# A change to a kernel

A Trainium2 kernel in raw Bass. Each change is traced through the code before it is run; then its result is given, and at the end why.

## The inputs

From the reference program:

~~~python
kernel_name = 'mk_pixart_seq_d2_seqx_r4_8d52cf'
~~~

The reference program's inputs, by name, type and shape:

~~~text
x: float32 [2, 1024, 256]
ctx_1024: float32 [2, 154, 256]
cond_1024: float32 [2, 256]
L0_xcond_Wq: float32 [256, 256]
L0_xcond_bq: float32 [256]
L0_xcond_Wkv: float32 [256, 512]
L0_xcond_bkv: float32 [512]
L0_xcond_Wp: float32 [256, 256]
L0_xcond_bp: float32 [256]
L0_xcond_Wss_q: float32 [256, 512]
L0_xcond_bss_q: float32 [512]
L0_xcond_Wss_kv: float32 [256, 512]
L0_xcond_bss_kv: float32 [512]
L1_xcond_ln_gamma: float32 [256]
L1_xcond_ln_beta: float32 [256]
L1_xcond_Wq: float32 [256, 256]
L1_xcond_Wk: float32 [256, 256]
L1_xcond_Wv: float32 [256, 256]
L1_xcond_router_W: float32 [768, 3]
L1_xcond_router_b: float32 [3]
L1_xcond_e_w1: float32 [3, 768, 512]
L1_xcond_e_b1: float32 [3, 512]
L1_xcond_e_w2: float32 [3, 512, 256]
L1_xcond_e_b2: float32 [3, 256]
L1_xcond_gate_w1: float32 [768, 256]
L1_xcond_gate_b1: float32 [256]
L1_xcond_gate_w2: float32 [256, 256]
L1_xcond_gate_b2: float32 [256]
L1_xcond_out_w: float32 [256, 256]
L1_xcond_out_b: float32 [256]
~~~

## The kernel

This version passes the check below. Parts that the changes do not touch are left out, as marked.

~~~python
from contextlib import ExitStack
import numpy as np
import concourse.bass as bass
from concourse import mybir
F32 = mybir.dt.float32
F32R = mybir.dt.float32r
I32 = mybir.dt.int32
ALU = mybir.AluOpType
ACT = mybir.ActivationFunctionType
AXX = mybir.AxisListType.X
P = 128
B, LQ, D = 2, 1024, 256
LK = 154
NH, DH = 16, 16
KC = D // P
CT = 512
NC = B * LQ // CT
CPB = NC // B
TJ = CT // P
GH = 4
NG = NH // GH
NU = NG + 1
GR = NC * NG
KP = 160
KT = LK - P
E, RH = 3, 512
HB = E * RH // P
GB = D // P
M1 = HB + GB
W1N = M1 * P
SC1 = LK + E
EPS = 1e-5
TAIL3 = 96
PAIR = ((slice(0, 64), slice(64, 128)), (slice(64, 128), slice(0, 64)))
# ... lines 35 to 41 stand in the diff
    _at += _w
SMW = _at
SHAPES = {
# ... lines 45 to 52 left out
def build(nc, dram, out):
    ctx = ExitStack()
    with ctx:
        def sem(name):
            return ctx.enter_context(nc.semaphore(name))
        def sb(name, shape, dt=F32, where=ctx):
            return where.enter_context(nc.sbuf_tensor(name, list(shape), dt))
        pair = ctx.enter_context(nc.psum_tensor("pair", [P, 2, 512], F32))
        bank = [ctx.enter_context(nc.psum_tensor(f"bank{i}", [P, 512], F32)) for i in range(6)]
# ... lines 62 to 74 stand in the diff
        ctxt = sb("ctx_sb", (P, 3, D), F32, pre0)
# ... lines 76 to 81 stand in the diff
        raw.close()
        w2l = sb("w2l", (P, HB, D), F32R)
        b2 = sb("b2", (P, E, D))
        ab1 = sb("ab1", (P, M1, B))
        kq = sb("kq", (P, KC, B, SC1))
        vf = sb("vf", (P, KC, B, KP))
        vt = sb("vt", (P, KC, B, 32))
        mr = sb("mr", (P, B, E, LK))
        cr = sb("cr", (P, B, E))
# ... lines 91 to 95 left out
        def sm(name, i=0, n=1):
            return small[:, SM[name][0] + i:SM[name][0] + i + n]
        ops = ExitStack()
        ctxT = sb("ctxT_sb", (P, KC, B, KP), F32, ops)
        pw = sb("pw", (P, 3, KC, D), F32, ops)
        pk = sb("pk", (P, KC, B, KP), F32, ops)
        outb = sb("outb_sb", (P, D), F32, ops)
# ... lines 103 to 111 left out
        sb("place", (P, KC, W1N))
        l0 = ExitStack()
        KRW, KKW = GH * LK, GH * P
        keys_ = sb("keys", (P, B, NG, KRW + KKW + 2 * P), F32R, l0)
        kr, kk = keys_[:, :, :, 0:KRW], keys_[:, :, :, KRW:KRW + KKW]
        kt = keys_[:, :, :, KRW + KKW:KRW + KKW + 2 * P].rearrange("p b g (s n) -> p b g s n", s=2)
        bp = sb("bp_sb", (P, D), F32, l0)
        wp = sb("wp_sb", (P, KC, D), F32, l0)
        wqh = sb("wqh", (P, KC, NG, P), F32R, l0)
        wql = sb("wql", (P, KC, NG, P), F32R, l0)
        ssc = sb("ssc", (P, 8, B), F32, l0)
        vmain = sb("vmain", (P, B, NH, 32), F32, l0)
        vtail = sb("vtail", (P, B, NG, P), F32, l0)
# ... lines 125 to 130 left out
        warm = sb("warm", (P, 1), F32, l0)
        csilu = sb("csilu", (P, KC, B), F32, l0)
# ... lines 133 to 150 stand in the diff
        mh, ml, mt = m_[:, :, 0, :], m_[:, :, 1, :], m_[0:TAIL3, :, 2, :]
        gw2 = sb("gw2_sb", (P, KC, D), F32, l1)
# ... lines 153 to 177 left out
        l1.close()
# ... lines 179 to 194 stand in the diff
        pj_d, qh_r, ql_r = sem("proj_done"), sem("qh_ready"), sem("ql_ready")
        s1_d, mx_d, nm_d = sem("rowscores_done"), sem("max_done"), sem("shift_added")
        st_d, ex_d, av_d, u_r = sem("keyscores_done"), sem("exp_done"), sem("av_done"), sem("u_ready")
        uz_d, z_r, zt_d, zt_r = sem("uz_done"), sem("z_ready"), sem("zt_done"), sem("zt_ready")
        wp_d, xb_r, x1_r = sem("wp_done"), sem("xb_ready"), sem("x1_ready")
        m_mm, mt_r, m_h, m_l = sem("m_mm"), sem("tail_keys_copied"), sem("m_hi"), sem("m_lo")
        l_r, l_t, nf_r, nh_r, nl_r = sem("l_ready"), sem("l_taken"), sem("nxf_ready"), sem("nxh_ready"), sem("nxl_ready")
        sc_d, nm1_r, e1_d, pn_r, w_t = sem("sc_done"), sem("nmx_ready"), sem("e1_done"), sem("pn_ready"), sem("w_taken")
        wh_r, w_r, lg_r, le_r, pr_r = sem("wh_ready"), sem("w_ready"), sem("lg_ready"), sem("le_ready"), sem("pr_ready")
        h_mm, h_r, g_mm, gz_r, th_r = sem("h_mm"), sem("h_ready"), sem("g_mm"), sem("gz_ready"), sem("th_ready")
        w2_r, hh_r, hl_r = sem("w2_split"), sem("hidden_hi"), sem("hidden_lo")
        y_mm, y_r, f_r, o_r = sem("y_mm"), sem("y_used"), sem("delta_ready"), sem("out_ready")
# ... lines 207 to 228 stand in the diff
                fill = [()] * 6
                first = list(front1(0))
                if c > 0 and gi < 2:
                    fill = [(s,) for t in (0, 1) for s in tile_steps(TJ * (c - 1) + 2 * gi + t)]
# ... lines 233 to 248 left out
                for i in () if c and gi < 2 else (2, 5) if gi == 2 else (0, 2, 4, 5) if c == 0 or gi == 3 and prep < len(PREP) - 6 else (0, 2, 5):
                    if i == (5 if gi == 2 else 2) and c >= CPB:
                        fill[i] += (("m", 2 * (c - CPB) + gi - 2), ("m_taken", 2 * (c - CPB) + gi - 2))
# ... lines 252 to 257 stand in the diff
                order += [fill[5]]
# ... lines 259 to 307 left out
        def l1_steps():
# ... lines 309 to 335 left out
            yield from products(NC - 1, HB - 1)
# ... lines 337 to 342 stand in the diff
            return [B_F[0][:, :], B_F[1][:, :]] if c else B_S
# ... lines 344 to 346 left out
        def walk(steps, parts):
            for s in steps:
                if s[0] in parts:
                    parts[s[0]](*s[1:])
        block = ctx.enter_context(nc.Block())
        @block.sync
        def _(sp):
# ... lines 354 to 366 stand in the diff
                if n == 1:
                    sp.wait_ge(prep_r, len(OPS))
# ... lines 369 to 385 left out
        def _(pool):
            count = [0]
            def link(ins):
                count[0] += 1
# ... lines 390 to 414 stand in the diff
                for j in (2 * half, 2 * half + 1):
                    n = TJ * c + j
                    pool.wait_ge(ln_r, n + 1)
                    g_.tensor_tensor(x[:, n, :], x[:, n, :], bp[:], ALU.add).then_inc(xb_r, 1)
# ... lines 419 to 432 left out
            def piece(i):
                o = slice(256 * i, 256 * i + 256)
                pool.wait_ge(ld_b[i], 16)
                g_.tensor_copy(w1h[:, :, o], stage[1][:]).then_inc(w1_r, 1)
                pool.wait_ge(w1_r, 2 * i + 1)
                g_.tensor_tensor(w1l[:, :, o], stage[1][:], w1h[:, :, o], ALU.subtract).then_inc(w1_r, 1)
                if i + 1 < NW1:
# ... lines 440 to 447 stand in the diff
            pool.wait_ge(m_h, m_hi(MTAIL))
# ... lines 449 to 454 left out
            def final(n):
                pool.wait_ge(f_r, n + 1)
                g_.tensor_tensor(x[:, n, :], x[:, n, :], acc[:, n % TJ, :], ALU.add).then_inc(o_r, 1)
            walk(l1_steps(), {"hsplit": hsplit, "final": final, "ln_stats": lambda c: newton(NC + c)})
        @block.scalar
        def _(act):
            def load(dst, name):
# ... lines 462 to 486 stand in the diff
                if c:
                    act.wait_ge(xl_r, 2 * (c - 1) + half + 1)
                o = 2 * P * half
# ... lines 490 to 515 stand in the diff
                act.wait_ge(pj_d, g + 1)
                if g == 0:
                    act.wait_ge(xq_0, 2)
                if g >= 2:
                    act.wait_ge(st_d, (GH + 1) * (g - 1))
                for s_, (r, low) in enumerate(PAIR):
                    A(xq[r, g % 2, s_, :], B_P[g % 2][r, :], ACT.Identity,
                      bias=small[r, SM["bq"][0] + g % NG:SM["bq"][0] + g % NG + 1]).then_inc(qh_r, 1)
            def keys(g, k):
                n = (GH + 1) * g + k
                act.wait_ge(st_d, n + 1)
# ... lines 527 to 540 stand in the diff
            def ztr(n):
# ... lines 542 to 581 left out
            def hidden(c, m):
# ... lines 583 to 588 left out
                else:
# ... lines 590 to 592 left out
                    dst = hid[:, q % 2, :]
                A(dst, B_H[n % 2][:, :], ACT.Silu, bias=ab1[:, m, c // CPB:c // CPB + 1]).then_inc(h_r, 1)
            def gate(n):
                act.wait_ge(gz_r, n + 1)
                if n >= TJ:
# ... lines 598 to 604 stand in the diff
        def _(dve):
            V = nc.vector
            count = [0]
            def link(ins):
                count[0] += 1
                ins.then_inc(dch, 1)
                dve.wait_ge(dch, count[0])
            def stats(tiles):
# ... lines 613 to 643 left out
            def xsplit(c, half):
                o = slice(2 * P * half, 2 * P * half + 2 * P)
                dve.wait_ge(xf_r, KC * (2 * c + half + 1))
                if c:
                    dve.wait_ge(pj_d, NG * c)
# ... lines 649 to 654 stand in the diff
            rsqrt(TJ, 3)
# ... lines 656 to 658 left out
            def adaln(half):
                dve.wait_ge(ss_mm, 2 - half)
                for i in (4 * half, 4 * half + 2):
                    ins = V.scalar_tensor_tensor(ssc[:, i:i + 2, :], SS_BANK[half][:, B * i:B * (i + 2)].rearrange("p (m b) -> p m b", b=B),
                                                 1.0 if i % 4 == 0 else 0.0, sm("bss", i, 2).unsqueeze(2).broadcast_to([P, 2, B]),
# ... lines 664 to 728 stand in the diff
                stats([(j, x[:, TJ * c + j, :]) for j in (2 * half, 2 * half + 1)])
            def chunk_rsqrt(c):
                guess().then_inc(rg_r, 1)
            def rows(g, q):
# ... lines 733 to 747 left out
            def uz(n):
# ... lines 749 to 753 left out
                V.tensor_tensor(z[:, n % 2, :].rearrange("p (h d) -> p h d", h=NH), heads[:, :, 0:DH],
                                rz[:].unsqueeze(2).broadcast_to([P, NH, DH]), ALU.mult).then_inc(z_r, 1)
            def wproj(n):
                dve.wait_ge(wp_d, n + 1)
                dve.wait_ge(xb_r, n + 1)
# ... lines 759 to 766 stand in the diff
                elif t[0] == "anchor_t":
                    m0 = 4 * t[1]
                    w = min(4, M1 - m0)
                    ins = V.tensor_tensor(ab1[:, m0:m0 + w, :], src[:, 0:32 * w].rearrange("p (m c) -> p m c", m=w)[:, :, 0:B],
                                          sm("b1", m0, w).unsqueeze(2).broadcast_to([P, w, B]), ALU.add)
# ... lines 772 to 786 stand in the diff
                    w = 2 - t[1]
                    dve.wait_ge(ld["outb"], 16)
                    ins = V.tensor_tensor(b2[:, 2 * t[1]:2 * t[1] + w, :], src[:, 0:w * D].rearrange("p (e n) -> p e n", e=w),
                                          outb[:].unsqueeze(1).broadcast_to([P, w, D]), ALU.add)
                else:
                    ins = V.tensor_tensor(cr[:], src[:, 0:B * E].rearrange("p (b e) -> p b e", b=B),
                                          sm("rb", 0, E).unsqueeze(1).broadcast_to([P, B, E]), ALU.add)
                ins.then_inc(prep_r, 1)
# ... lines 795 to 903 left out
            def final(n):
                c, j = divmod(n, TJ)
                dve.wait_ge(y_r, TJ * (E * c + E - 1) + j + 1)
                dve.wait_ge(th_r, n + 1)
                V.scalar_tensor_tensor(acc[:, j, :], th[:, j, :], 1.0, acc[:, j, :], ALU.add, ALU.mult).then_inc(f_r, 1)
# ... lines 909 to 915 stand in the diff
        @block.tensor
        def _(pe):
            mm = nc.tensor.matmul
            def same(column):
                return column.broadcast_to([P, P])
            def passes(dst, terms, first=True, last=True, free=False):
                for i, (a, b_) in enumerate(terms):
                    ins = mm(dst, a, b_, start=first and i == 0, stop=last and i == len(terms) - 1,
                             skip_group_check=free)
                return ins
# ... lines 926 to 935 stand in the diff
                w = P if t < 2 else 64
# ... lines 937 to 944 left out
            def xt(c, half):
                bank_ = ln_bank(c, half)
                if (c, half) != (0, 1):
                    take_tok(xf_r, KC * (2 * c + half + 1))
                for j in (2 * half, 2 * half + 1):
                    pe.wait_ge(ln_r, TJ * c + j + 1)
                    for k in range(KC):
                        ins = nc.tensor.transpose(bank_[:, 2 * P * k + P * (j % 2):2 * P * k + P * (j % 2) + P],
                                                  lnt[:, j, P * k:P * k + P], ident[:])
# ... lines 954 to 986 stand in the diff
                terms = [(wqh[:, k, gi, :], xh[:, k, :]), (wqh[:, k, gi, :], xl[:, k, :]), (wql[:, k, gi, :], xh[:, k, :])]
# ... lines 988 to 990 left out
            def rows(g, q):
# ... lines 992 to 999 stand in the diff
                    pe.wait_ge(mx_d, n)
# ... lines 1001 to 1004 left out
            def shift(g):
# ... lines 1006 to 1011 left out
            def keys(g, k):
# ... lines 1013 to 1038 stand in the diff
                for j in range(GH):
                    pe.wait_ge(ex_d, (GH + 1) * g + j + 1)
# ... lines 1041 to 1072 left out
            def prep(n):
# ... lines 1074 to 1088 left out
                elif t[0] == "w2":
                    pe.wait_ge(ld_a[4 + t[1]], 16)
                    pe.wait_ge(ld["outw"], 16)
# ... lines 1092 to 1097 stand in the diff
                    pe.wait_ge(ld["pwk" if t[0] == "pk" else "pwv"], 16)
                    ins = passes(bk_[:, 0:B * KP], [(w[:, k, P * t[1]:P * t[1] + P], ctxT[:, k].rearrange("p b n -> p (b n)"))
# ... lines 1100 to 1190 left out
            def part(c, m):
# ... lines 1192 to 1196 left out
                for j in range(TJ):
                    if r == 0 and q and j % 2 == 0:
                        pe.wait_ge(y_r, TJ * (E * c + e - 1) + j + 2)
                    hi, lo = hs[:, q % 3, 0, P * j:P * j + P], hs[:, q % 3, 1, P * j:P * j + P]
                    ins = passes(y_tile(j), [(hi, w2h[:, m, :]), (lo, w2h[:, m, :]), (hi, w2l[:, m, :])],
                                 first=r == 0 and j % 2 == 0, last=r == 3, free=True)
# ... lines 1203 to 1209 stand in the diff
def laid_out(v):
# ... lines 1211 to 1213 left out
    x, ctx_, cond = f("x"), f("ctx_1024"), f("cond_1024")
    zeros = lambda *s: np.zeros(s, x.dtype)
# ... lines 1216 to 1223 left out
    bk, low, one = cols(twice(bkv[None, :D])[0]), (p % 32 >= DH)[:, None], (p % 32 == DH)[:, None]
    a["small"] = np.concatenate([np.asarray(v, dtype=np.float32) for v in (
# ... lines 1226 to 1243 stand in the diff
    a["ctxT"] = cT
    a["wss"] = chunks(np.concatenate([f("L0_xcond_Wss_q"), f("L0_xcond_Wss_kv")], axis=1)).reshape(P, KC, 8, P)
# ... lines 1246 to 1260 left out
    dram = {n: nc.dram_tensor(f"in_{n}", s, F32, kind="ExternalInput").ap() for n, s in SHAPES.items()}
# ... lines 1262 to 1265 left out
~~~

## The check

Each version is built for the chip and then run in the instruction-level simulator with its race detector on. The run must end, and the outputs must be finite and agree with the reference within bounds. A version can fail by a data race, a semaphore race, a deadlock, NaN or inf, wrong values, a read of memory that it has not written, or a refusal by the build. The simulator fills memory that was never written with NaN and refuses most reads of bytes that still belong to an earlier tile. The race detector takes semaphore waits and drains, with what follows from them, as order. Queue order serves between TensorE's matmuls and transposes, except in the row-tile case below; on another engine it does not order a compute instruction's write after an earlier compute instruction's read, whatever the distance. It also counts as data races, when nothing orders them, two engines on one PSUM bank and 32-partition quadrant, reads included; two matmuls from different row tiles of one tiling mode into one bank and quadrant; and two Pool instructions in which different Q7 cores both read or both write the same 16 partitions, the cores being counted from each operand's start partition. A wait on an engine's compute instruction covers its earlier compute instructions. Most reads of SBUF or PSUM bytes last written under another tensor's name are refused, padding included.

## Change 1, to the kernel above

~~~diff
--- before.py
+++ after.py
@@ -35,7 +35,7 @@
 SM = {}
 _at = 0
 for _n, _w in (("cond", KC * B), ("bss", 8), ("bq", NG), ("bk", NG), ("gamma", KC), ("beta", KC),
-               ("b1", M1), ("rb", E), ("bkl", NG), ("bkh", NG), ("m0", 1), ("m1", 1), ("m26", 1),
+               ("b1", M1), ("rb", E), ("bkl", NG), ("bkh", NG), ("m0", 1), ("m1", 1), ("mvt", GH),
                ("mrow", GH), ("mkey", 2), ("mtail", 2 * GH), ("rwn", KC * E),
                ("rwa", KC * E), ("rwe", KC * E), ("eb2", KC * E), ("cond4", KC * 32)):
     SM[_n] = (_at, _at + _w)
@@ -62,13 +62,16 @@
         B_S, B_P, B_ST, B_U, B_TOK = [pair[:, i, :] for i in range(2)], bank[0:2], bank[2:4], bank[4], bank[5]
         B_Y, B_G, B_SC, B_H, B_F = B_S, bank[0], bank[1], bank[2:4], bank[4:6]
         SS_BANK = [B_U, B_P[1]]
-        K_BANK = [B_ST[0], B_ST[1], B_P[0], B_P[1]]
-        V_BANK = [B_U, B_TOK, B_ST[0], B_ST[1]]
+        V_BANK = [B_U, B_TOK]
         M_BANK = [B_TOK] * 4 + [(B_H[0], B_H[1], B_G)[n % 3] for n in range(8)]
         x = sb("x_sb", (P, NC * TJ, D))
         small = sb("small_sb", (P, SMW))
         ident = sb("ident_sb", (P, P))
         negI = sb("negI", (P, P), F32R)
+        early = ExitStack()
+        zeros = sb("zeros", (P, 512), F32R, early)
+        kc1 = sb("kc1", (P, NG, 2, KP), F32R, early)
+        early.close()
         w1h = sb("w1h", (P, KC, W1N), F32R)
         w1l = sb("w1l", (P, KC, W1N), F32R)
         pre0 = ExitStack()
@@ -76,6 +79,7 @@
         vtf = sb("vtf", (P, D), F32, pre0)
         bv = sb("bv_sb", (P, D), F32, pre0)
         xkv = sb("xkv", (P, KC, B, KP), F32, pre0)
+        wk = sb("wk_sb", (P, KC, NG, P), F32, pre0)
         pre0.close()
         raw = ExitStack()
         w2 = sb("w2", (P, HB, D), F32, raw)
@@ -133,18 +137,20 @@
         outw = sb("outw_sb", (P, KC, D), F32, l0)
         pre = ExitStack()
         wss = sb("wss_sb", (P, KC, 8, P), F32, pre)
-        wk = sb("wk_sb", (P, KC, NG, P), F32, pre)
+        xkv4 = sb("xkv4", (P, KC, B, GH, 32), F32, pre)
+        kc0 = sb("kc0", (P, NG, 2, KP), F32R, pre)
+        wq = sb("wq_sb", (P, KC, NG, P), F32, pre)
+        pre.close()
+        pt = sb("pt", (P, GH + 1, CT), F32, l0)
+        u = sb("u", (P, NU, CT), F32, l0)
+        xq = sb("xq", (P, 2, 2, CT), F32R, l0)
+        pre = ExitStack()
         wv = sb("wv_sb", (P, KC, D), F32, pre)
-        wq = sb("wq_sb", (P, KC, NG, P), F32, pre)
-        xkv4 = sb("xkv4", (P, KC, B, GH, 32), F32, pre)
-        klo = sb("klo", (P, 2, B, LK), F32R, pre)
-        kc = sb("kc", (P, NG, 2, B, KP), F32R, pre)
+        klo = sb("klo", (P, 2, LK), F32R, pre)
         pre.close()
-        xq = sb("xq", (P, 2, 2, CT), F32R, l0)
         z = sb("z", (P, 2, D), F32, l0)
         zt = sb("zt", (P, 2, KC, P), F32, l0)
-        pt = sb("pt", (P, GH + 1, CT), F32, l0)
-        u = sb("u", (P, NU, CT), F32, l0)
+        kc = (kc0, kc1)
         l0.close()
         l1 = ExitStack()
         m_ = sb("m_ev", (P, B, 3, W1N), F32R, l1)
@@ -179,16 +185,17 @@
         ld = {n: sem(f"ld_{n}") for n in SHAPES if n not in ("x", "wss", "w1n", "w1a", "ew2T")}
         ld_ss = [sem("ld_wss_q"), sem("ld_wss_kv")]
         ld_x = [sem(f"ld_x{c}") for c in range(NC)]
-        NW1 = W1N // 256
+        NW1, PIECE0 = W1N // 256, 2
         PE_PIECES = [("w1a", i) for i in range(4)] + [("ew2T", i) for i in range(3)]
         ld_a, ld_b = [sem(f"ld_piece{i}") for i in range(7)], [sem(f"ld_w1n{i}") for i in range(NW1)]
         stored = sem("stored")
-        kc_0, xq_0 = sem("key_pads_cleared"), sem("query_low_rows_cleared")
+        kc_0, xq_0, warm_r = sem("key_pads_cleared"), sem("query_low_rows_cleared"), sem("zeros_ready")
         silu_d, ss_mm, ss_r = sem("silu_done"), sem("ss_mm"), sem("ss_ready")
         zeroed, neg_r, wq_r = sem("zeroed"), sem("neg_ready"), sem("wq_split")
         cl_r, cl_t, xkv_r, x4_r, ones_r = sem("ctx_ln"), sem("ctx_t"), sem("xkv_ready"), sem("xkv4_ready"), sem("ones_ready")
         kg1_r = sem("lo_rows_hi")
         k_mm, kh_r, kg_r, v_mm, v_r = sem("k_mm"), sem("kh_ready"), sem("kg_ready"), sem("v_mm"), sem("v_ready")
+        vf_r = sem("value_features_ready")
         kr_r, kk_r, kt_r = sem("row_keys_ready"), sem("key_blocks_ready"), sem("key_tails_ready")
         prep_mm, prep_r, w1_r = sem("prep_mm"), sem("prep_ready"), sem("w1_split")
         ln_r, ln_t, xf_r, xh_r, xl_r = sem("ln_ready"), sem("ln_taken"), sem("xf_ready"), sem("xh_ready"), sem("xl_ready")
@@ -207,22 +214,19 @@
         rg_r, rs_r = sem("rsqrt_guess"), sem("rsqrt_ready")
         dch, pch = sem("vector_chain"), sem("pool_chain")
         ANCHOR = [[("anchor", i), ("anchor_t", i)] for i in range(4)]
-        OPS = [("pk", 0), ("v", 0), ("pk", 1), ("v", 1), ("kq", 0), ("b2", 0), ("kq", 1), ("b2", 1)]
+        OPS = [("pk", 0), ("v", 0), ("pk", 1), ("v", 1), ("kq", 0), ("kq", 1), ("b2", 0), ("b2", 1)]
         W2P = [[("w2", i, hf) for hf in range(2)] for i in range(3)]
-        PREP = OPS + [*ANCHOR[0], ("mr", 0), *ANCHOR[1], ("mr", 1), *ANCHOR[2], ("cr",), *ANCHOR[3],
+        PREP = OPS + [("k1", 0), ("k1", 1), *ANCHOR[0], ("mr", 0), *ANCHOR[1], ("mr", 1), *ANCHOR[2], ("cr",), *ANCHOR[3],
                       *W2P[0], *W2P[1], *W2P[2]]
         PI = {t: n for n, t in enumerate(PREP)}
         def tile_steps(n):
             return ("uz", n), ("zt", n), ("wp", n)
         def l0_steps():
-            yield from (("proj", 0, 0), ("proj", 0, 1))
-            for q in range(TJ):
-                yield ("rows", 0, q)
-                yield ("val", q)
-            yield ("shift", 0)
-            yield from (("proj", 1, 0), ("proj", 1, 1))
-            yield ("place", 1)
-            prep = 0
+            yield from (("kc", 0), ("kr", 0, 0), ("proj", 0, 0), ("proj", 0, 1), ("kc", 1), ("wq", 1))
+            yield from (("rows", 0, 0), ("val", 0), ("prep", 0), ("kk", 0, 0), ("rows", 0, 1), ("kc", 2), ("prep", 1))
+            yield from (("rows", 0, 2), ("kc", 3), ("prep", 2), ("rows", 0, 3), ("val", 1), ("kr", 0, 1), ("prep", 3))
+            yield from (("shift", 0), ("proj", 1, 0), ("proj", 1, 1), ("kk", 0, 1), ("prep", 4), ("prep", 5))
+            prep = 6
             for g in range(GR):
                 c, gi = divmod(g, NG)
                 n, m = g + 1, g + 2
@@ -252,6 +256,9 @@
                     elif prep < len(PREP):
                         fill[i] += (("prep", prep),)
                         prep += 1
+                if g in (2, 3):
+                    for i in range(3):
+                        fill[2 * i] += (("second", 3 * (g - 2) + i),)
                 more = n < GR
                 order = [("keys", g, 0), more and ("rows", n, 0), ("keys", g, 1), fill[0], ("keys", g, 2), more and ("rows", n, 1), ("keys", g, 3), fill[1], ("keys", g, 4), more and ("rows", n, 2), fill[2], m < GR and ("proj", m, 0), more and ("rows", n, 3), fill[3], ("av", g), fill[4], more and ("shift", n), m < GR and ("proj", m, 1)] if gi != 2 else [
                          ("keys", g, 0), more and ("rows", n, 0), ("keys", g, 1), fill[0], ("keys", g, 2), more and ("rows", n, 1), ("keys", g, 3), fill[1], ("keys", g, 4), more and ("rows", n, 2), fill[2], more and ("rows", n, 3), fill[3], ("av", g), fill[4], more and ("shift", n), m < GR and ("proj", m, 0), m < GR and ("proj", m, 1)]
@@ -337,6 +344,8 @@
         LAST = TJ * (NC - 1)
         def tok_bank(n, step):
             return B_TOK if n < LAST else (B_TOK, B_U)[(3 * (n - LAST) + step) % 2]
+        def key_psum(gi):
+            return B_ST[gi % 2][:, 0:LK]
         def ln_bank(c, half):
             return B_S[0] if (c, half) == (0, 1) else B_TOK
         def feat(c):
@@ -354,13 +363,21 @@
             def load(dst, name):
                 sp.dma_start(dst, dram[name]).then_inc(ld[name], 16)
             load(small[:], "small")
-            for half in (1, 0):
-                sp.dma_start(wss[:, :, 4 * half:4 * half + 4, :], dram["wss"][:, :, 4 * half:4 * half + 4, :]).then_inc(ld_ss[half], 16)
-                if half:
-                    load(wk[:], "wk")
+            sp.dma_start(wss[:, :, 4:8, :], dram["wss"][:, :, 4:8, :]).then_inc(ld_ss[1], 16)
+            load(ident[:], "ident")
+            load(wk[:], "wk")
+            sp.dma_start(wss[:, :, 0:4, :], dram["wss"][:, :, 0:4, :]).then_inc(ld_ss[0], 16)
+            load(wq[:], "wq")
             load(wv[:], "wv")
             load(bv[:], "bv")
+            load(ctxT[:], "ctxT")
+            load(pw[:, 1], "pwk")
+            load(pw[:, 2], "pwv")
+            load(pw[:, 0], "pwqT")
+            load(outw[:], "outw")
+            load(outb[:], "outb")
             load(wp[:], "wp")
+            load(bp[:], "bp")
             for c in range(1, NC):
                 sp.dma_start(x[:, TJ * c:TJ * c + TJ, :], dram["x"][:, TJ * c:TJ * c + TJ, :]).then_inc(ld_x[c], 16)
             for n, (name, i) in enumerate(PE_PIECES):
@@ -390,25 +407,27 @@
                 ins.then_inc(pch, 1)
                 pool.wait_ge(pch, count[0])
             g_ = nc.gpsimd
+            g_.memset(kc0[:, :, :, LK:KP].bitcast(F32), 0.0).then_inc(kc_0, 1)
+            g_.memset(kc1[:, :, :, LK:KP].bitcast(F32), 0.0).then_inc(kc_0, 1)
+            pool.wait_ge(kc_0, 2)
+            g_.memset(xq[64:P, :, 0, :].bitcast(F32), 0.0).then_inc(xq_0, 1)
+            pool.wait_ge(xq_0, 1)
+            g_.memset(xq[0:64, :, 1, :].bitcast(F32), 0.0).then_inc(xq_0, 1)
+            pool.wait_ge(xq_0, 2)
             g_.memset(nm[:].bitcast(F32), 0.0).then_inc(zeroed, 1)
-            g_.memset(kc[:, :, :, :, LK:KP].bitcast(F32), 0.0).then_inc(kc_0, 1)
             link(g_.memset(vmain[:], 0.0))
             g_.memset(vmain[:, :, :, DH:DH + 1], 1.0).then_inc(zeroed, 1)
             g_.memset(vtail[:], 0.0).then_inc(zeroed, 1)
             pool.wait_ge(zeroed, 3)
             pool.wait_ge(ld["small"], 16)
-            for j in range(GH):
-                r = slice(32 * j, 32 * j + 32)
-                link(g_.tensor_copy(vtail[r, :, :, 32 * j + DH:32 * j + DH + 1].rearrange("p b g o -> p (b g) o"),
-                                    small[r, SM["m26"][0]:SM["m26"][1]].unsqueeze(1).broadcast_to([32, B * NG, 1])))
-            pool.wait_ge(ss_mm, 2)
-            g_.memset(xq[GH * 16:P, :, 0, :].bitcast(F32), 0.0).then_inc(xq_0, 1)
-            pool.wait_ge(xq_0, 1)
-            g_.memset(xq[0:GH * 16, :, 1, :].bitcast(F32), 0.0).then_inc(xq_0, 1)
-            pool.wait_ge(xq_0, 2)
+            link(g_.tensor_copy(vtail[:].rearrange("p b g (j n) -> p (b g) j n", j=GH)[:, :, :, DH:DH + 1],
+                                sm("mvt", 0, GH).unsqueeze(1).unsqueeze(3).broadcast_to([P, B * NG, GH, 1])))
             g_.tensor_copy(kq[:, :, :, LK:SC1], sm("rwn", 0, KC * E).rearrange("p (k e) -> p k e", k=KC)
                            .unsqueeze(2).broadcast_to([P, KC, B, E])).then_inc(ones_r, 1)
             pool.wait_ge(ones_r, 1)
+            pool.wait_ge(xkv_r, KC * B)
+            g_.tensor_copy(xkv4[:].rearrange("p k b a n -> p (k b) a n"), xkv[:, :, :, P:KP].rearrange("p k b n -> p (k b) n")
+                           .unsqueeze(2).broadcast_to([P, KC * B, GH, 32])).then_inc(x4_r, 1)
             def xb(c, half):
                 if (c, half) == (0, 0):
                     pool.wait_ge(ld["bp"], 16)
@@ -440,8 +459,12 @@
                     pool.wait_ge(w1_r, 2 * i + 2)
                     pool.dma_start(stage[1][:], dram["w1n"][:, :, 256 * (i + 1):256 * (i + 2)]).then_inc(ld_b[i + 1], 16)
             def av(g):
-                if g < NW1:
-                    piece(g)
+                if g == PIECE0 + 2:
+                    pool.wait_ge(kr_r, 3 * GH)
+                    pool.wait_ge(kk_r, 3 * GH)
+                    pool.wait_ge(kt_r, 6)
+                if 0 <= g - PIECE0 < NW1:
+                    piece(g - PIECE0)
             pool.wait_ge(ln_t, 2)
             pool.dma_start(stage[1][:], dram["w1n"][:, :, 0:256]).then_inc(ld_b[0], 16)
             walk(l0_steps(), {"xt": xb, "keys": first_xb, "av": av, "rsqrt": newton, "ln_stats": lambda c: newton(NC + c)})
@@ -462,25 +485,16 @@
                 act.dma_start(dst, dram[name]).then_inc(ld[name], 16)
             load(ctxt[:], "ctx")
             act.dma_start(x[:, 0:TJ, :], dram["x"][:, 0:TJ, :]).then_inc(ld_x[0], 16)
-            load(ident[:], "ident")
-            load(wq[:], "wq")
             A = nc.scalar.activation
             act.wait_ge(ld["small"], 16)
             A(csilu[:], small[:, 0:KC * B].rearrange("p (k b) -> p k b", k=KC), ACT.Silu).then_inc(silu_d, 1)
-            load(bp[:], "bp")
-            load(ctxT[:], "ctxT")
-            load(pw[:, 0], "pwqT")
-            load(pw[:, 1], "pwk")
-            load(pw[:, 2], "pwv")
-            load(outw[:], "outw")
-            load(outb[:], "outb")
+            A(warm[:], sm("bq"), ACT.Exp)
             act.wait_ge(ss_r, 1)
             act.wait_ge(cl_t, 1)
-            for k in range(KC):
-                for b in range(B):
-                    for dst, o, w in ((0, P * b, P), (P, B * P + 32 * b, 32)):
-                        A(xkv[:, k, b, dst:dst + w], B_S[k][:, o:o + w], ACT.Identity, bias=ssc[:, 6 + k, b:b + 1],
-                          scale=ssc[:, 4 + k, b:b + 1]).then_inc(xkv_r, 1)
+            for b in range(B):
+                for k in range(KC):
+                    A(xkv[:, k, b, :], B_S[k][:, KP * b:KP * b + KP], ACT.Identity, bias=ssc[:, 6 + k, b:b + 1],
+                      scale=ssc[:, 4 + k, b:b + 1]).then_inc(xkv_r, 1)
             def xt(c, half):
                 b = c // CPB
                 act.wait_ge(ln_t, 2 * c + half + 1)
@@ -490,26 +504,51 @@
                 for k in range(KC):
                     A(xf[:, k, o:o + 2 * P], ln_bank(c, half)[:, 2 * P * k:2 * P * k + 2 * P], ACT.Identity, bias=ssc[:, 2 + k, b:b + 1],
                       scale=ssc[:, k, b:b + 1]).then_inc(xf_r, 1)
-            for gi in range(NG):
+            def key_parts(b, gi, src):
+                if b == 0 and gi >= 2:
+                    act.wait_ge(kg_r, gi - 1)
+                elif b:
+                    act.wait_ge(kg_r, NG + gi // 2 if gi >= 2 else NG - 1 + gi)
+                if b and gi == 3:
+                    act.wait_ge(prep_r, 1 + PI[("k1", 0)])
+                A(klo[:, gi % 2], src, ACT.Identity, bias=sm("bkl", gi), scale=sm("m1")).then_inc(kg1_r, 1)
+                for s_, (r, low) in enumerate(PAIR):
+                    A(kc[b][low, gi, s_, 0:LK], src[r], ACT.Identity, bias=small[r, SM["bkh"][0] + gi:SM["bkh"][0] + gi + 1],
+                      scale=small[r, SM["m0"][0]:SM["m0"][1]]).then_inc(kh_r, 1)
+            def kc_(gi):
                 act.wait_ge(k_mm, gi + 1)
-                k4 = K_BANK[gi][:, 0:B * KP].rearrange("p (b n) -> p b n", b=B)[:, :, 0:LK]
-                if gi >= 2:
-                    act.wait_ge(kg_r, gi - 1)
-                A(klo[:, gi % 2], k4, ACT.Identity, bias=sm("bkl", gi), scale=sm("m1")).then_inc(kg1_r, 1)
-                for s_, (r, low) in enumerate(PAIR):
-                    A(kc[low, gi, s_, :, 0:LK], k4[r], ACT.Identity, bias=small[r, SM["bkh"][0] + gi:SM["bkh"][0] + gi + 1],
-                      scale=small[r, SM["m0"][0]:SM["m0"][1]]).then_inc(kh_r, 1)
-                if gi == 1:
-                    act.wait_ge(ss_r, 2)
-                    xt(0, 0)
-                    xt(0, 1)
-            A(warm[:], sm("bq"), ACT.Exp)
-            def blocks(b):
-                act.wait_ge(kc_0, 1)
-                act.wait_ge(kg_r, NG)
+                key_parts(0, gi, key_psum(gi))
+            def blocks(b, part):
+                g0, g1 = ((0, 1), (1, NG))[part]
+                act.wait_ge(kc_0, 2)
+                act.wait_ge(kg_r, g1)
                 for j in range(GH):
-                    A(kk[:, b, :, P * j:P * j + P], kc[:, :, j // 2, b, 0:P], ACT.Copy, scale=sm("mkey", j % 2)).then_inc(kk_r, 1)
-            blocks(0)
+                    A(kk[:, 0, g0:g1, P * j:P * j + P], kc0[:, g0:g1, j // 2, 0:P], ACT.Copy, scale=sm("mkey", j % 2)).then_inc(kk_r, 1)
+            def second(j):
+                if j < GH:
+                    act.wait_ge(kg_r, NG + 2)
+                    act.wait_ge(prep_r, 1 + PI[("k1", 1)])
+                    A(kk[:, 1, :, P * j:P * j + P], kc1[:, :, j // 2, 0:P], ACT.Copy, scale=sm("mkey", j % 2)).then_inc(kk_r, 1)
+            def prep(n):
+                t, src = PREP[n], B_TOK
+                if t[0] not in ("pk", "v", "kq", "k1"):
+                    return
+                act.wait_ge(prep_mm, n + 1)
+                v4 = src[:, 0:B * KP].rearrange("p (b n) -> p b n", b=B)
+                if t[0] == "pk":
+                    A(pk[:, t[1]], v4, ACT.Copy).then_inc(prep_r, 1)
+                elif t[0] == "kq":
+                    A(kq[:, t[1], :, 0:LK], v4[:, :, 0:LK], ACT.Copy, scale=D ** -0.5).then_inc(prep_r, 1)
+                elif t[0] == "v":
+                    A(vf[:, t[1]], v4, ACT.Copy).then_inc(vf_r, 1)
+                    act.wait_ge(vf_r, t[1] + 1)
+                    A(vt[:, t[1]], v4[:, :, P:KP], ACT.Copy).then_inc(prep_r, 1)
+                else:
+                    for gi in (2 * t[1], 2 * t[1] + 1):
+                        key_parts(1, gi, v4[:, gi % 2, 0:LK])
+            act.wait_ge(ss_r, 2)
+            xt(0, 0)
+            xt(0, 1)
             def proj(g, k):
                 if k < KC - 1:
                     return
@@ -527,14 +566,15 @@
                 if k == 0 and g:
                     act.wait_ge(av_d, g)
                 if n == 0:
-                    act.wait_ge(v_r, 2 * B)
+                    act.wait_ge(v_r, B)
                 A(pt[:, k, :], B_ST[n % 2][:, :], ACT.Exp, scale=DH ** -0.5).then_inc(ex_d, 1)
             def av(g):
                 c = g // NG
                 act.wait_ge(av_d, g + 1)
                 if g == 0:
-                    act.wait_ge(kr_r, B)
-                    act.wait_ge(kt_r, B)
+                    act.wait_ge(kr_r, 2 * GH)
+                    act.wait_ge(kt_r, 4)
+                    act.wait_ge(wq_r, 4)
                 if g >= NU:
                     act.wait_ge(uz_d, TJ * ((g - NU) // NG + 1))
                 A(u[:, g % NU, :], B_U[:, :], ACT.Copy).then_inc(u_r, 1)
@@ -598,7 +638,7 @@
                     act.wait_ge(o_r, n - TJ + 1)
                 A(th[:, n % TJ, :], gz[:, n % 2, :], ACT.Tanh, scale=0.5).then_inc(th_r, 1)
             first = {"m_taken": mpiece, "nxf": nxf_, "exp": exp, "wsplit": wsplit, "router": router}
-            walk(l0_steps(), {"xt": xt, "place": blocks, "proj": proj, "keys": keys, "av": av, "zt": ztr, **first})
+            walk(l0_steps(), {"xt": xt, "kc": kc_, "kk": blocks, "second": second, "prep": prep, "proj": proj, "keys": keys, "av": av, "zt": ztr, **first})
             walk(between_steps(), {"zt": ztr, **first})
             walk(l1_steps(), {"nxf": nxf_, "exp": exp, "wsplit": wsplit, "router": router, "hidden": hidden, "gate": gate})
         @block.vector
@@ -649,6 +689,7 @@
                 V.tensor_copy(xh[:, :, o], xf[:, :, o]).then_inc(xh_r, 1)
                 dve.wait_ge(xh_r, 2 * c + half + 1)
                 V.tensor_tensor(xl[:, :, o], xf[:, :, o], xh[:, :, o], ALU.subtract).then_inc(xl_r, 1)
+            V.memset(zeros[:].bitcast(F32), 0.0).then_inc(warm_r, 1)
             link(V.memset(mv[:], 1.0))
             dve.wait_ge(ld["ctx"], 16)
             stats([(TJ + t, ctxt[0:P if t < 2 else 64, t, :]) for t in range(3)])
@@ -664,65 +705,72 @@
                                                  ALU.add, ALU.add)
                 ins.then_inc(ss_r, 1)
             dve.wait_ge(ld["small"], 16)
-            adaln(1)
             dve.wait_ge(ld_x[0], 16)
             stats([(j, x[:, j, :]) for j in range(TJ)])
+            adaln(1)
             rsqrt(0, TJ)
             norm(0, 0)
             norm(0, 1)
-            dve.wait_ge(ld["wq"], 16)
-            V.tensor_copy(wqh[:], wq[:]).then_inc(wq_r, 1)
-            dve.wait_ge(wq_r, 1)
-            V.tensor_tensor(wql[:], wq[:], wqh[:], ALU.subtract).then_inc(wq_r, 1)
             adaln(0)
+            def wq_split(part):
+                o = slice(0, 1) if part == 0 else slice(1, NG)
+                dve.wait_ge(ld["wq"], 16)
+                V.tensor_copy(wqh[:, :, o], wq[:, :, o]).then_inc(wq_r, 1)
+                dve.wait_ge(wq_r, 2 * part + 1)
+                V.tensor_tensor(wql[:, :, o], wq[:, :, o], wqh[:, :, o], ALU.subtract).then_inc(wq_r, 1)
+            wq_split(0)
+            xsplit(0, 0)
+            xsplit(0, 1)
             dve.wait_ge(ld["ident"], 16)
             V.tensor_scalar(negI[:], ident[:], -1.0, None, ALU.mult).then_inc(neg_r, 1)
-            dve.wait_ge(xkv_r, 2 * KC * B)
-            for k in range(KC):
-                ins = V.tensor_copy(xkv4[:, k, :, :, :], xkv[:, k, :, P:KP].unsqueeze(2).broadcast_to([P, B, GH, 32]))
-            ins.then_inc(x4_r, 1)
-            for gi in range(NG):
-                dve.wait_ge(kh_r, 2 * gi + 2)
-                dve.wait_ge(kg1_r, gi + 1)
-                k4 = K_BANK[gi][:, 0:B * KP].rearrange("p (b n) -> p b n", b=B)[:, :, 0:LK]
+            dve.wait_ge(kc_0, 2)
+            dve.wait_ge(zeroed, 3)
+            def key_low(b, gi, src):
+                n = NG * b + gi
+                dve.wait_ge(kh_r, 2 * n + 2)
+                dve.wait_ge(kg1_r, n + 1)
                 for s_, (r, low) in enumerate(PAIR):
-                    ins = V.scalar_tensor_tensor(kc[r, gi, s_, :, 0:LK], k4[r], small[r, SM["bk"][0] + gi:SM["bk"][0] + gi + 1],
+                    ins = V.scalar_tensor_tensor(kc[b][r, gi, s_, 0:LK], src[r], small[r, SM["bk"][0] + gi:SM["bk"][0] + gi + 1],
                                                  klo[r, gi % 2], ALU.add, ALU.subtract)
-                ins.then_inc(kg_r, 1)
-                if gi == 1:
-                    xsplit(0, 0)
-                    xsplit(0, 1)
-            dve.wait_ge(kg_r, NG)
-            dve.wait_ge(kc_0, 1)
-            def place(b):
+                return ins
+            def kc_(gi):
+                key_low(0, gi, key_psum(gi)).then_inc(kg_r, 1)
+            def row_keys(b, g0, g1, j):
+                V.tensor_scalar(kr[:, b, g0:g1, LK * j:LK * j + LK], kc[b][:, g0:g1, j // 2, 0:LK], sm("mrow", j), None,
+                                ALU.mult).then_inc(kr_r, 1)
+            def tail_keys(b, g0, g1, s_):
+                V.tensor_tensor(kt[:, b, g0:g1, s_, :].rearrange("p g (j n) -> p g j n", j=GH),
+                                kc[b][:, g0:g1, s_, P:KP].unsqueeze(2).broadcast_to([P, g1 - g0, GH, 32]),
+                                sm("mtail", GH * s_, GH).unsqueeze(1).unsqueeze(3).broadcast_to([P, g1 - g0, GH, 32]),
+                                ALU.mult).then_inc(kt_r, 1)
+            def place(b, part):
+                g0, g1 = ((0, 1), (1, NG))[part]
+                dve.wait_ge(kg_r, g1)
                 for j in range(GH):
-                    ins = V.tensor_scalar(kr[:, b, :, LK * j:LK * j + LK], kc[:, :, j // 2, b, 0:LK], sm("mrow", j), None, ALU.mult)
-                ins.then_inc(kr_r, 1)
+                    row_keys(0, g0, g1, j)
                 for s_ in range(2):
-                    ins = V.tensor_tensor(kt[:, b, :, s_, :].rearrange("p g (j n) -> p g j n", j=GH),
-                                          kc[:, :, s_, b, P:KP].unsqueeze(2).broadcast_to([P, NG, GH, 32]),
-                                          sm("mtail", GH * s_, GH).unsqueeze(1).unsqueeze(3).broadcast_to([P, NG, GH, 32]), ALU.mult)
-                ins.then_inc(kt_r, 1)
-            place(0)
-            def val(n):
-                b, tail = n % B, n // B
-                src = V_BANK[n]
-                if n == 0:
+                    tail_keys(0, g0, g1, s_)
+            def second(i):
+                dve.wait_ge(kg_r, NG + 2)
+                dve.wait_ge(prep_r, 1 + PI[("k1", 1)])
+                if i < GH:
+                    row_keys(1, 0, NG, i)
+                else:
+                    tail_keys(1, 0, NG, i - GH)
+            def val(b):
+                src = V_BANK[b]
+                if b == 0:
                     dve.wait_ge(ld["bv"], 16)
                     dve.wait_ge(zeroed, 3)
-                dve.wait_ge(v_mm, n + 1)
-                if not tail:
-                    V.tensor_tensor(vmain[:, b, :, 0:DH], src[:, 0:D].rearrange("p (h d) -> p h d", h=NH),
-                                    bv[:].rearrange("p (h d) -> p h d", h=NH), ALU.add).then_inc(v_r, 1)
-                else:
-                    link(V.tensor_tensor(vtf[:], src[:, 0:D], bv[:], ALU.add))
-                    for j in range(GH):
-                        r = slice(32 * j, 32 * j + 32)
-                        ins = V.tensor_scalar(vtail[r, b, :, 32 * j:32 * j + DH],
-                                              vtf[r, :].rearrange("p (g j d) -> p g j d", g=NG, j=GH)[:, :, j, :],
-                                              small[r, SM["m26"][0]:SM["m26"][1]], None, ALU.mult)
-                    ins.then_inc(v_r, 1)
-                    dve.wait_ge(v_r, n + 1)
+                    dve.wait_ge(ones_r, 1)
+                dve.wait_ge(v_mm, b + 1)
+                V.tensor_tensor(vmain[:, b, :, 0:DH], src[:, 0:D].rearrange("p (h d) -> p h d", h=NH),
+                                bv[:].rearrange("p (h d) -> p h d", h=NH), ALU.add)
+                link(V.tensor_tensor(vtf[:], src[:, D:2 * D], bv[:], ALU.add))
+                V.tensor_tensor(vtail[:, b, :, :].rearrange("p g (j n) -> p g j n", j=GH)[:, :, :, 0:DH],
+                                vtf[:].rearrange("p (g j d) -> p g j d", g=NG, j=GH),
+                                sm("mvt", 0, GH).unsqueeze(1).unsqueeze(3).broadcast_to([P, NG, GH, DH]),
+                                ALU.mult).then_inc(v_r, 1)
             def chunk_stats(c, half):
                 if half == 0:
                     dve.wait_ge(ld_x[c], 16)
@@ -759,8 +807,15 @@
                 V.tensor_tensor(x[:, n, :], tok_bank(n, 2)[:, 0:D], x[:, n, :], ALU.add).then_inc(x1_r, 1)
             def prep(n):
                 t = PREP[n]
+                if t[0] in ("pk", "v", "kq"):
+                    return
                 dve.wait_ge(prep_mm, n + 1)
                 src = B_TOK
+                if t[0] == "k1":
+                    dve.wait_ge(kh_r, 2 * (NG + 2 * t[1] + 2))
+                    key_low(1, 2 * t[1], src[:, 0:LK]).then_inc(kg_r, 1)
+                    key_low(1, 2 * t[1] + 1, src[:, KP:KP + LK]).then_inc(prep_r, 1)
+                    return
                 if t[0] == "anchor":
                     w = 32 * min(4, M1 - 4 * t[1])
                     ins = V.tensor_copy(anr[0:w, :], src[0:w, 0:P])
@@ -772,15 +827,6 @@
                 elif t[0] == "w2":
                     r = 4 * t[1] + 2 * t[2]
                     ins = V.tensor_copy(w2[:, r:r + 2, :], src[:, :].rearrange("p (r n) -> p r n", r=2))
-                elif t[0] == "pk":
-                    ins = V.tensor_copy(pk[:, t[1]], src[:, 0:B * KP].rearrange("p (b n) -> p b n", b=B))
-                elif t[0] == "kq":
-                    ins = V.tensor_scalar(kq[:, t[1], :, 0:LK], src[:, 0:B * KP].rearrange("p (b n) -> p b n", b=B)[:, :, 0:LK],
-                                          D ** -0.5, None, ALU.mult)
-                elif t[0] == "v":
-                    v4 = src[:, 0:B * KP].rearrange("p (b n) -> p b n", b=B)
-                    link(V.tensor_copy(vf[:, t[1]], v4))
-                    ins = V.tensor_copy(vt[:, t[1]], v4[:, :, P:KP])
                 elif t[0] == "mr":
                     ins = V.tensor_copy(mr[:, t[1]], src[:, 0:E * LK].rearrange("p (e n) -> p e n", e=E))
                 elif t[0] == "b2":
@@ -909,7 +955,7 @@
             front_parts = {"ln_stats": ln_stats, "ln": ln, "nxf": nxsplit, "score": score, "weights": weights, "wsplit": wsplit,
                            "router": router}
             out_parts = {"uz": uz, "wp": wproj, "m_taken": mpiece}
-            walk(l0_steps(), {"val": val, "place": place, "stats": chunk_stats, "rsqrt": chunk_rsqrt, "norm": norm, "split": xsplit, "rows": rows, "shift": shift, "prep": prep,
+            walk(l0_steps(), {"kc": kc_, "kr": place, "wq": wq_split, "second": second, "val": val, "stats": chunk_stats, "rsqrt": chunk_rsqrt, "norm": norm, "split": xsplit, "rows": rows, "shift": shift, "prep": prep,
                               **out_parts, **front_parts})
             walk(between_steps(), {**out_parts, **front_parts})
             walk(l1_steps(), {"gate": gate, "w2_split": w2_split, "hsplit": hsplit, "bias": bias, "sum": expert_sum, "final": final, **front_parts})
@@ -926,10 +972,18 @@
             def ss(half):
                 for m in range(4 * half, 4 * half + 4):
                     ins = passes(SS_BANK[half][:, B * m:B * m + B], [(wss[:, k, m, :], csilu[:, k, :]) for k in range(KC)])
+                    if m % 4 == 1:
+                        keep_warm(1)
                 ins.then_inc(ss_mm, 1)
+            def keep_warm(n):
+                for _ in range(n):
+                    mm(B_P[0][:, :], zeros[:, 0:P], zeros[:, :], start=True, stop=True)
+            pe.wait_ge(warm_r, 1)
+            keep_warm(13)
             pe.wait_ge(ld_ss[1], 16)
             pe.wait_ge(silu_d, 1)
             ss(1)
+            keep_warm(2)
             pe.wait_ge(ld["ident"], 16)
             for t in range(3):
                 pe.wait_ge(cl_r, t + 1)
@@ -954,33 +1008,34 @@
                 ins.then_inc(ln_t, 1)
             pe.wait_ge(ld_ss[0], 16)
             ss(0)
+            keep_warm(1)
+            def key_proj(b, gi, dst):
+                return passes(dst, [(wk[:, k, gi, :], xkv[:, k, b, :]) for k in range(KC)])
             pe.wait_ge(ld["wk"], 16)
-            pe.wait_ge(xkv_r, 2 * KC * B)
-            for g in range(NG):
-                passes(K_BANK[g][:, 0:B * KP],
-                       [(wk[:, k, g, :], xkv[:, k, :, :].rearrange("p b n -> p (b n)")) for k in range(KC)]).then_inc(k_mm, 1)
-                if g == 1:
-                    xt(0, 0)
-                    xt(0, 1)
-            def val(n):
-                b, tail = n % B, n // B
-                if n == 0:
+            pe.wait_ge(xkv_r, KC)
+            key_proj(0, 0, B_ST[0][:, 0:KP]).then_inc(k_mm, 1)
+            pe.wait_ge(xkv_r, KC * B)
+            xt(0, 0)
+            xt(0, 1)
+            key_proj(0, 1, B_ST[1][:, 0:KP]).then_inc(k_mm, 1)
+            def kc_(gi):
+                if gi >= 2:
+                    pe.wait_ge(kg_r, gi - 1)
+                    key_proj(0, gi, B_ST[gi % 2][:, 0:KP]).then_inc(k_mm, 1)
+            def val(b):
+                if b == 0:
                     pe.wait_ge(ld["wv"], 16)
                     pe.wait_ge(x4_r, 1)
                     pe.wait_ge(ss_r, 2)
-                elif n == 1:
+                else:
                     take_tok(v_r, 2)
-                else:
-                    pe.wait_ge(kg_r, n - 1)
-                passes(V_BANK[n][:, 0:D],
-                       [((xkv4[:, k, b, :, :].rearrange("p a n -> p (a n)") if tail else xkv[:, k, b, 0:P]), wv[:, k, :])
-                        for k in range(KC)]).then_inc(v_mm, 1)
+                passes(V_BANK[b][:, 0:D], [(xkv[:, k, b, 0:P], wv[:, k, :]) for k in range(KC)])
+                passes(V_BANK[b][:, D:2 * D], [(xkv4[:, k, b, :, :].rearrange("p a n -> p (a n)"), wv[:, k, :])
+                                               for k in range(KC)]).then_inc(v_mm, 1)
             def proj(g, k):
                 c, gi = divmod(g, NG)
-                if g == 0:
-                    pe.wait_ge(wq_r, 2)
                 if g < 2:
-                    pe.wait_ge(kg_r, g + 3)
+                    pe.wait_ge(wq_r, 2 * g + 2)
                 else:
                     pe.wait_ge(ql_r, 2 * (g - 1))
                 pe.wait_ge(xl_r, 2 * (c + 1))
@@ -992,8 +1047,8 @@
                 c, gi = divmod(g, NG)
                 n = TJ * g + q
                 pe.wait_ge(qh_r, 2 * g + 2)
-                if gi == 0 and q == 0 and c % CPB == 0:
-                    pe.wait_ge(kr_r, c // CPB + 1)
+                if q == 0 and g in (0, 1, GR // B):
+                    pe.wait_ge(kr_r, GH * (1 + g if g < 2 else 3))
                 if n == 0:
                     pe.wait_ge(xq_0, 2)
                 if n:
@@ -1013,26 +1068,26 @@
                 c, gi = divmod(g, NG)
                 b = c // CPB
                 n = (GH + 1) * g + k
-                if k == 0 and g % (NC * NG // B) == 0:
-                    pe.wait_ge(kk_r, GH * (b + 1))
+                if k == 0 and g in (0, 1, GR // B):
+                    pe.wait_ge(kk_r, GH * (1 + g if g < 2 else 3))
                 if k in (0, 2):
                     pe.wait_ge(ql_r, 2 * g + 1 + k // 2)
                 if n == 0:
-                    pe.wait_ge(v_r, 2 * B)
+                    pe.wait_ge(kg_r, NG)
                 if n >= 2:
                     pe.wait_ge(ex_d, n - 1)
                 if k < GH:
                     terms = [(kk[:, b, gi, P * k:P * k + P], xq[:, g % 2, k // 2, :])]
                 else:
-                    if g % (NC * NG // B) == 0:
-                        pe.wait_ge(kt_r, b + 1)
+                    if g in (0, 1, GR // B):
+                        pe.wait_ge(kt_r, 2 * (1 + g if g < 2 else 3))
                     terms = [(kt[:, b, gi, s, :], xq[:, g % 2, s, :]) for s in range(2)]
                 passes(B_ST[n % 2][:, :], terms).then_inc(st_d, 1)
             def av(g):
                 c, gi = divmod(g, NG)
                 b = c // CPB
                 if g == 0:
-                    pe.wait_ge(v_r, 2 * B)
+                    pe.wait_ge(v_r, B)
                     pe.wait_ge(ones_r, 1)
                 else:
                     pe.wait_ge(u_r, g)
@@ -1092,6 +1147,9 @@
                     for r in range(2):
                         o = P * (2 * t[2] + r)
                         ins = passes(bk_[:, D * r:D * r + D], [(st[:, k, o:o + P], outw[:, k, :]) for k in range(KC)])
+                elif t[0] == "k1":
+                    for gi in (2 * t[1], 2 * t[1] + 1):
+                        ins = key_proj(1, gi, bk_[:, KP * (gi % 2):KP * (gi % 2) + KP])
                 elif t[0] in ("pk", "v"):
                     pe.wait_ge(ld["ctxT"], 16)
                     w = pw[:, 1 if t[0] == "pk" else 2]
@@ -1203,7 +1261,7 @@
                 ins.then_inc(y_mm, 1)
             rows_parts = {"uz": uz, "zt": ztr, "wp": wproj, "m": mpiece}
             front_parts = {"nxt": nxt, "score": score, "wtr": wtr}
-            walk(l0_steps(), {"xt": xt, "val": val, "proj": proj, "rows": rows, "shift": shift, "keys": keys, "av": av, "prep": prep,
+            walk(l0_steps(), {"xt": xt, "kc": kc_, "val": val, "proj": proj, "rows": rows, "shift": shift, "keys": keys, "av": av, "prep": prep,
                               **rows_parts, **front_parts})
             walk(between_steps(), {**rows_parts, **front_parts})
             walk(l1_steps(), {"nxt": nxt, "score": score, "wtr": wtr, "hidden": hidden, "gate": gate, "part": part})
@@ -1226,18 +1284,17 @@
         chunks(cond.T).reshape(P, -1), cols(bss), cols(twice(f("L0_xcond_bq")[None])[0]), bk,
         cols(f("L1_xcond_ln_gamma")), cols(f("L1_xcond_ln_beta")), cols(w1r), rep(f("L1_xcond_router_b")),
         np.where(low, bk, 0), np.where(low, 0, bk) + one,
-        1 - low, low, (p % 32 < KT)[:, None],
+        1 - low, low, np.stack([(p // 32 == j) & (p % 32 < KT) for j in range(GH)], axis=1),
         np.stack([p // 32 == j for j in range(GH)], axis=1), np.stack([p // 32 % 2 == i for i in range(2)], axis=1),
         np.stack([(p // 32 % 2 == j % 2) & (j // 2 == s) for s in range(2) for j in range(GH)], axis=1),
         chunks(rw[0:D]).reshape(P, -1), chunks(rw[2 * D:]).reshape(P, -1),
         chunks(rw[D:2 * D]).reshape(P, -1), chunks(f("L1_xcond_e_b2").T).reshape(P, -1),
         np.pad(chunks(cond.T), ((0, 0), (0, 0), (0, 32 - B))).reshape(P, -1))], axis=1)
     a["ident"] = np.eye(P, dtype=np.float32)
-    ct = zeros(P, 3, D)
+    ct = zeros(3 * P, D)
     for b in range(B):
-        ct[:, b] = ctx_[b, 0:P]
-        ct[32 * b:32 * b + KT, 2] = ctx_[b, P:]
-    a["ctx"] = ct
+        ct[KP * b:KP * b + LK] = ctx_[b]
+    a["ctx"] = ct.reshape(3, P, D).transpose(1, 0, 2)
     cT = zeros(P, KC, B, KP)
     for b in range(B):
         cT[:, :, b, 0:LK] = chunks(ctx_[b].T)
~~~

### Trace

1. Hunks in order.
- `SM`: `m26` (1 column) becomes `mvt` (GH=4).
- Banks: `K_BANK` goes, `V_BANK` becomes `[B_U, B_TOK]`. New `zeros` and `kc1` lie under `w1h`; `wk` moves into `pre0`.
- l0 layout: `kc` is split into `kc0`/`kc1`; `pt`, `u`, `xq`, `z`, `zt` are re-placed.
- Semaphores: `warm_r` and `vf_r` are new, `PIECE0 = 2`.
- Steps: new prelude, `k1` preps, `second` at g=2,3.
- Loads move mostly to sync.
- Pool: memsets move to the front, it now writes `xkv4`, pieces start at g=2.
- ACT: `key_parts`, `blocks`, `second` and part of `prep`.
- DVE: `key_low`, `row_keys`, `tail_keys`, new `val`.
- PE: `keep_warm`, `key_proj`, new thresholds.
- Host: packed `ctx`, `mvt`.

2. `small`: 154 columns become 157, so 616 bytes become 628. `np.stack([...(p // 32 == j) & (p % 32 < KT)...], axis=1)` gives (128,4), matching width GH.

3. `early` against `w1h`. `zeros` takes bytes 0..2048 and `kc1` 4·2·160·4 = 5120 bytes, 2048..7168. A row of `w1h` per k is 1792·4 = 7168 bytes. Piece i writes 1024i..1024i+1024 and the same at +7168. Pieces 0 and 1 (g=2,3) touch only `zeros` and the k=1 half. Piece 2 (g=4) is the first over `kc1`, and Pool first waits `kr_r` 12, `kk_r` 12, `kt_r` 6. The increments are kr 4+4+4, kk 4+4+4 and kt 2+2+2, so all `kc1` readers are done. `zeros` is last read by `keep_warm(1)` before `xt(0,0)`; the stage DMA feeding piece 0 waits `ln_t` 2, which covers it. Closed.

4. `pre0`: 3072+1024+1024+2560+4096 = 11776 bytes, inside the 12288 of `w2`/`w2l`. `w2` is first written by the `w2` preps, long after `("k1", 1)`, the last reader of `wk` and `xkv`; DVE waits `prep_mm` there. Closed.

5. l0 offsets: wss 0..8192, xkv4 ..10240, kc0 ..15360, wq ..19456; pt 0..10240, u ..20480, xq ..28672; wv/z ..30720; klo (1232 bytes) under zt, end 32768. The old peak of this part was 33184, so space shrinks.
- `pt` over wss and xkv4: ACT waits `v_r` B=2 at n=0. DVE raised it after `v_mm`, which covers PE's reads. Closed.
- `u` over kc0 and wq: ACT waits `kr_r` 8, `kt_r` 4, `wq_r` 4. Is ACT's own read of kc0 in `blocks(0, 1)` ordered before its `u` write? Queue order does not serve. `av_d` 1 follows PE's `ex_d` waits on exps later than `blocks`, so a wait covers it. Closed.
- `zt` over klo: ACT's `second` waits `prep_r` 10, after DVE's last klo read; `zt` starts at g≥4. `z` over wv: DVE waited `v_mm` 2. Closed.
- `xq` overlaps none of the early tensors, so its memset needs no `ss_mm`.

6. Pool cores. `xq[64:P]` starts at partition 64, so its cores differ from a full memset. `pool.wait_ge(kc_0, 2)` stands before it, `xq_0` 1 between the halves, `xq_0` 2 after. The `vtail` copy spans all partitions and follows `zeroed` 3. The `xkv4` copy merges (k b) cleanly and waits `xkv_r` 4, the full KC·B. It reads no PSUM. Closed.

7. First-batch keys. PE does gi=0 into `B_ST[0]` after `xkv_r` 2 (b is now the outer loop, so both k of b=0), and gi=1 into `B_ST[1]`. `kc_(2)` waits `kg_r` 1 and `kc_(3)` waits 2. DVE waits `kh_r` 2n+2 and `kg1_r` n+1 before reading the bank, so ACT and DVE never share it. `keys` n=0 waits `kg_r` 4 before reusing `B_ST`. klo slot reuse waits `kg_r` gi-1. Pads: DVE and ACT wait `kc_0` 2. Closed.

8. Second-batch keys. With prep=6, g=0 takes fills 0,2,4,5 as preps 6,7,8,9, so k1 0 and 1 are 8 and 9. ACT waits: gi=0 `kg_r` 3, gi=1 4, gi=2 5, gi=3 5 and `prep_r` 9. DVE raises `kg_r` to 5 and `prep_r` to 9 in k1 0, then 6 and 10. DVE waits `kh_r` 12, then 16, so both ACT groups leave `B_TOK` before DVE reads it. `second` waits `kg_r` 6 and `prep_r` 10. Two groups at columns 0 and 160 of one bank run one after the other, so the second start harms nothing: the Trainium skill's PSUM page says it clears bits, not data. No cycle.

9. Can `prep_r`, now raised by ACT and DVE, be met by different increments? All preps use `B_TOK`, so PE's take for prep n must follow the release of n-1, and each consumer waits `prep_mm` n+1. Around `val(1)` the chain is `prep_r` 3, `v_r` 2, then prep 3. The body of `take_tok` is left out. `vt` carries the increment after `vf_r`, covering `vf`. SP's wait for 8 still covers all OPS, and k1 reads nothing from `ops`.

10. `val`. `vtf` is one buffer: val(0) reads it, val(1) rewrites it on DVE. Is there a wait between? PE `rows(0,3)` waits `mx_d` 3, raised by DVE rows after val(0); PE val(1) follows it, and DVE waits `v_mm` 2. Closed. `vtail` off-block columns get finite·0 = 0, and column DH is Pool's, ordered by `ones_r`. B_U was free: PE waits `ss_r` 2. The two products fill columns 0..255 and 256..511, one bank.

11. `ctx` packing: rows 160b..160b+153, 320 rows = 128+128+64, matching `w = P if t < 2 else 64`. ACT reads columns 160b..160b+160, within 320. The zero pad rows normalise finitely through EPS. The transposes' destination columns are left out; the old reads at 0, 128, 256+32b fit P·t.

12. `keep_warm` writes `bank[0]`; `ss` uses B_U and bank[1], and the first reader of bank[0] comes after `proj(0)`. `zeros` is written by DVE before `warm_r` 1. Neighbours are TensorE only.

13. Thresholds: rows and keys at g=0,1,8 wait kr and kk 4, 8, 12 and kt 2, 4, 6. All producers precede them in step order: part 1 in the prelude, `second` at g=2,3. `proj` waits `wq_r` 2 then 4, with `("wq", 1)` before `proj(1)`. Before the walk, DVE's `xsplit(0,0)` needs ACT's `xt`, which needs PE's `xt`, `xkv_r` and `ss_r` 2, all already issued. xt(0,1) in `B_S[0]` follows `xkv_r` 4. The DVE reordering of stats and `adaln(1)` touches separate slots. Loads moved to sync keep their own semaphores.

14. No fault is found. The riskiest access is Pool's piece 2 over `kc1`, closed by `pool.wait_ge(kr_r, 3 * GH)` and its two companions; next is `u` over `kc0`, closed by `kr_r` 8, `kt_r` 4 and the `av_d` chain. What remains uncertain is in lines left out. The forecast is a pass.

Verdict before the run: it passes the check (chance of passing: 83 in 100).

### Result

The version passed the check.

## Why change 1 passed

A near version failed with a data race:

~~~text
PsumBankConflict: PSUM bank conflict (core 0): Activation READ(bank2) and the earlier PE WRITE(bank2) both use PSUM bank 4, partitions 0-31, and nothing orders them: the earlier instruction is PE instruction #52 and engine Activation is only synchronized with PE instructions through #50.
Prior Instruction I-2992 :  PE Matmult out=[dt.float32@bank2_set+160:[[512, 128], [1, 160]]] in=[dt.float32@xkv_set+320:[[640, 128], [1, 160]], dt.float32@wk_sb_set+640:[[1024, 128], [1, 128]]] start_tensor_calc=False stop_tensor_calc=True tile_size=(128, 128) tile_position=(0, 0)  update:S[k_mm]++1
[cut]
~~~

From that version to this one:

~~~diff
--- before.py
+++ after.py
@@ -346,5 +346,5 @@
             return B_TOK if n < LAST else (B_TOK, B_U)[(3 * (n - LAST) + step) % 2]
         def key_psum(gi):
-            return B_ST[gi // 2][:, KP * (gi % 2):KP * (gi % 2) + LK]
+            return B_ST[gi % 2][:, 0:LK]
         def ln_bank(c, half):
             return B_S[0] if (c, half) == (0, 1) else B_TOK
@@ -725,4 +725,5 @@
             V.tensor_scalar(negI[:], ident[:], -1.0, None, ALU.mult).then_inc(neg_r, 1)
             dve.wait_ge(kc_0, 2)
+            dve.wait_ge(zeroed, 3)
             def key_low(b, gi, src):
                 n = NG * b + gi
@@ -812,4 +813,5 @@
                 src = B_TOK
                 if t[0] == "k1":
+                    dve.wait_ge(kh_r, 2 * (NG + 2 * t[1] + 2))
                     key_low(1, 2 * t[1], src[:, 0:LK]).then_inc(kg_r, 1)
                     key_low(1, 2 * t[1] + 1, src[:, KP:KP + LK]).then_inc(prep_r, 1)
@@ -1016,6 +1018,9 @@
             xt(0, 0)
             xt(0, 1)
-            for gi in range(1, NG):
-                key_proj(0, gi, B_ST[gi // 2][:, KP * (gi % 2):KP * (gi % 2) + KP]).then_inc(k_mm, 1)
+            key_proj(0, 1, B_ST[1][:, 0:KP]).then_inc(k_mm, 1)
+            def kc_(gi):
+                if gi >= 2:
+                    pe.wait_ge(kg_r, gi - 1)
+                    key_proj(0, gi, B_ST[gi % 2][:, 0:KP]).then_inc(k_mm, 1)
             def val(b):
                 if b == 0:
@@ -1257,5 +1262,5 @@
             rows_parts = {"uz": uz, "zt": ztr, "wp": wproj, "m": mpiece}
             front_parts = {"nxt": nxt, "score": score, "wtr": wtr}
-            walk(l0_steps(), {"xt": xt, "val": val, "proj": proj, "rows": rows, "shift": shift, "keys": keys, "av": av, "prep": prep,
+            walk(l0_steps(), {"xt": xt, "kc": kc_, "val": val, "proj": proj, "rows": rows, "shift": shift, "keys": keys, "av": av, "prep": prep,
                               **rows_parts, **front_parts})
             walk(between_steps(), {**rows_parts, **front_parts})
~~~

The easiest break was at the first key products. PE has no wait that holds group 1 back until ACT has read group 0. In the near version group 1 went to `B_ST[gi // 2]`, which is `B_ST[0]` again, at column `KP * (gi % 2)` = 160.

The message fits this. PE #52 writes `bank2_set+160` from `xkv_set+320` (k=1, batch 0) and `wk_sb_set+640` (512 + 128, so k=1, group 1), and updates `k_mm`. ACT reads the same bank while synchronized only through #50. #52 is the instruction that raises `k_mm` to 2, and ACT is not yet synchronized with it, so the read is one of the group 0 reads in `key_parts`, after `k_mm` 1.

Disjoint columns do not help. The check, and the Trainium skill's PSUM page, count a conflict per bank and 32-partition quadrant.

Here `key_psum` returns `B_ST[gi % 2][:, 0:LK]`, and group 1 goes to `B_ST[1]`. Groups 2 and 3 reuse the two banks in `kc_` only after `pe.wait_ge(kg_r, gi - 1)`. DVE raises `kg_r` after waiting `kh_r` and `kg1_r`, so both readers have left the bank. Registering `"kc": kc_` in PE's walk issues those products.

A like hazard sits in `k1`, where ACT could read group 1 of `B_TOK` while DVE reads group 0. `dve.wait_ge(kh_r, 2 * (NG + 2 * t[1] + 2))` gives 12, then 16, and closes it. No shown message names that pair (not run).

On a chip. No chip run of this version is shown, and a pass in the simulator leaves that open.

The trace in hindsight. The forecast was right. Step 7 decided it: it puts group 0 in `B_ST[0]` and group 1 in `B_ST[1]`, then checks reuse by `kg_r` 1 and 2 and the ACT-to-DVE handover. Step 8 rightly covers the `B_TOK` sharing with `kh_r` 12 and 16. The trace ranked `kc1` and `u` as riskiest rather than these banks, but it did check them.

Step 9 rested on the left-out body of `take_tok`, step 10 on the `mx_d` increment in DVE's `rows`, step 11 on the left-out transpose columns, and step 12 partly on unprinted users of bank 0. The pass settles these for the simulator only.

To carry over. When a change packs several matmul outputs into one PSUM bank or moves a product earlier, check for each write that every other engine's read of that bank and quadrant is ordered before or after it, even at disjoint columns. Where two engines read one bank and quadrant, check that each read of one is ordered before or after every read of the other.
